# A change to a kernel

A Trainium2 kernel in raw Bass. Each change is traced through the code before it is run; then its result is given, and at the end why.

## The inputs

From the reference program:

~~~python
kernel_name = 'mk_flamingo_gated_d2_seqx_r4_ec4d10'
~~~

The reference program's inputs, by name, type and shape:

~~~text
x: float32 [4, 1024, 256]
ctx_1024: float32 [4, 77, 256]
mask_BxSxS2_bk0: bool [4, 1024, 77]
mask_1x1xSxS2_bk0: bool [1, 1, 1024, 77]
g_xattn: float32 [2]
g_ffn: float32 [2]
L0_xattn_Wq: float32 [256, 256]
L0_xattn_Wk: float32 [256, 256]
L0_xattn_Wv: float32 [256, 256]
L0_ffn_A: float32 [6, 100, 16]
L0_ffn_B: float32 [6, 16, 256]
L0_ffn_w_gate: float32 [256, 6]
L0_ffn_wt_w: float32 [256, 256]
L0_ffn_wt_b: float32 [256]
L0_ffn_wd_w: float32 [256, 256]
L0_ffn_wd_b: float32 [256]
L0_ffn_scale: float32 [1]
L1_xattn_Wv: float32 [16, 16]
L1_xattn_Wk: float32 [16, 16]
L1_xattn_Wq: float32 [16, 16]
L1_xattn_Wo: float32 [256, 256]
L1_xattn_bo: float32 [256]
L1_ffn_g_info: float32 [12, 2, 256]
L1_ffn_W_qkv: float32 [256, 768]
L1_ffn_W_proj: float32 [256, 256]
L1_ffn_b_proj: float32 [256]
~~~

## The kernel

This version passes the check below. Parts that the changes do not touch are left out, as marked.

~~~python
from contextlib import ExitStack
import numpy as np
import concourse.bass as bass
from concourse import mybir
F32 = mybir.dt.float32
BF16 = mybir.dt.bfloat16
U8 = mybir.dt.uint8
ALU = mybir.AluOpType
ACT = mybir.ActivationFunctionType
AX = mybir.AxisListType.X
B, S, C = 4, 1024, 256
KX = 77
H, D = 16, 16
E, L, R = 6, 100, 16
REG = 5
P = 128
T = B * S
NT = T // P
NC = T // 512
TB = S // P
UNITS = B * 4
# ... lines 22 to 27 left out
def build_program(nc, ins, out):
    ctx = ExitStack()
    with ctx:
# ... lines 31 to 34 left out
        X = sb("X", [P, NT, C])
# ... lines 36 to 45 left out
        identF = sb("identF", [P, P])
# ... lines 47 to 50 left out
        def bank(i, n=1):
            return ps[:, 512 * i:512 * (i + n)]
        W = sb("W", [P, 4608])
# ... lines 54 to 81 left out
        blk = sb("blk", [P, 8])
# ... lines 83 to 228 left out
            return HALVES.get(m)
        def score_bank1(n):
            return bank(4 + n % 3)
# ... lines 232 to 238 stand in the diff
        V2 = R3[:, :].rearrange("p (u k n) -> p u k n", u=UNITS, k=TB)
        OT2 = R1[:, :].rearrange("p (j b t) -> p j b t", j=2, b=B)
        PB2 = R5[:, 0:3072].bitcast(BF16).rearrange("p (u a j n) -> p u a j n", u=2, a=3, j=2)
# ... lines 242 to 247 left out
        VST = [R5[:, 1024 * n:1024 * n + 1024].rearrange("p (k j d) -> p k j d", k=TB, j=4) for n in range(2)]
# ... lines 249 to 253 left out
        KM = [R4[:, 2048:3072].bitcast(BF16).rearrange("p (j n) -> p j n", j=4),
              KM1[:, :].rearrange("p (j n) -> p j n", j=4)]
        PR = W[:, 0:4096].rearrange("p (u j n) -> p u j n", u=2, j=4)
# ... lines 257 to 267 stand in the diff
        sm2 = sb("sm2", [P, 936])
        qgc = sm2[:, 0:2]
        qg2 = sm2[:, 2:4]
        qgn = sm2[:, 4:6]
        blk32 = sm2[:, 840:872]
        qgb = sm2[:, 872:936].rearrange("p (j g) -> p j g", j=2)
        sums = W[:, 3840:4352]
        BBm = sm2[:, 24:152]
        Rfull = sm2[:, 152:192].rearrange("p (g r) -> p g r", g=8)
        Rsel = sm2[:, 192:197]
        rmask = sm2[:, 200:208]
# ... lines 279 to 285 stand in the diff
        mm2 = sm2[:, 472:474]
        mmr = sm2[0:2, 474:475]
        mmd = sm2[0:2, 476:478]
        ones2 = sm2[0:2, 480:608]
        mmb = sm2[:, 608:610]
        rng = sm2[:, 610:611]
        rrg = sm2[:, 611:612]
        clsT = sm2[:, 612:676].bitcast(BF16)
        onesb = sm2[0:1, 676:708].bitcast(BF16)
        rmx = sm2[:, 708:712]
        rnm = sm2[:, 712:716]
        rden = sm2[:, 716:720]
# ... lines 298 to 304 left out
        s_c2 = sem("class_constants")
        s_qp = sem("qkv_product")
# ... lines 307 to 313 left out
        s_krs = sem("k_residue")
        s_vf = sem("v_copied")
        s_ql = sem("q_part_l")
        s_kl = sem("k_part_l")
        s_qw = [sem(f"q_parts_written{n}") for n in range(2)]
        s_kw2 = [sem(f"k_parts_written{n}") for n in range(2)]
        s_qrr = sem("register_queries_kept")
# ... lines 321 to 329 left out
        s_crl = sem("register_key_row_loaded")
        s_rq = sem("register_scores")
        s_rm = sem("register_chain")
        s_rex = sem("register_probs")
        s_rpt = sem("register_probs_transposed")
        s_rpc = sem("register_probs_copied")
        s_rv = sem("register_values")
        s_rk = sem("register_masked")
        s_rsm = sem("register_summed")
        s_rgn = sem("register_kept")
# ... lines 340 to 351 left out
        s_od2 = [sem(f"out2_sorted{n}") for n in range(2)]
        s_dd2 = [sem(f"out2_factors_moved{n}") for n in range(2)]
        s_nd2 = sem("out2_divided")
        s_vst = sem("values_staged")
        s_vpre = sem("value_stage_preset")
        s_rc2 = sem("reciprocals")
        s_avg = sem("registers_averaged")
        s_out = sem("output_written")
        CLS_DONE = 23
        STACK2_DMAS = 14
# ... lines 362 to 375 stand in the diff
            add_tiles(2)
            PROLOGUE.append(("register transposes", b))
            add_tiles(2)
            PROLOGUE.append(("register values", b))
# ... lines 380 to 385 stand in the diff
        PLAN = [[("tile", n)] for n in range(32)]
        PLAN[2].insert(0, ("rows", 1))
        PLAN[18].insert(0, ("rows", 0))
        PLAN_LAST = [[] for _ in range(32)]
        PLAN_LAST[2].append(("rows", 1))
        PAIRS0 = 33
        TURNS = sum(len(x) for x in PLAN)
        SMALL = [("rows", 1), ("rows", 0)]
        def small_turn(u, what, arg):
            return 2 * u + SMALL.index((what, arg))
        USERS = [("score", n) for n in range(4 * SHIFT)]
        for u in range(UNITS):
            last = u + 1 == UNITS
# ... lines 399 to 415 left out
        def _(sp):
# ... lines 417 to 426 left out
            for i, n in enumerate(("g_xattn", "g_ffn")):
                sp.dma_start(graw[:, 2 * i:2 * i + 2],
                             ins[n].rearrange("(a n) -> a n", a=1).to_broadcast([P, 2])).then_inc(s_g, 16)
# ... lines 430 to 439 left out
            sp.dma_start(fscale, ins["scale"].rearrange("(a n) -> a n", a=1).to_broadcast([P, 1])).then_inc(s_wf, 16)
            sp.dma_start(wo1[:, :, :], ins["wo1T"].rearrange("(j p) n -> p j n", p=P)).then_inc(s_w1, 16)
            sp.dma_start(wproj[:, :, :], ins["wproj"].rearrange("(j p) n -> p j n", p=P)).then_inc(s_w1, 16)
            sp.dma_start(bo1[:, :], ins["bo1"].rearrange("(a n) -> a n", a=1).to_broadcast([P, C])).then_inc(s_w1, 16)
            sp.dma_start(bp2[:, :], ins["bproj"].rearrange("(a n) -> a n", a=1).to_broadcast([P, C])).then_inc(s_w1, 16)
# ... lines 445 to 483 left out
            def write_qk(dst, c, filled, written):
                rows = slice(C * (c // 2), C * (c // 2) + C)
                t = slice(512 * (c % 2), 512 * (c % 2) + 512)
                sp.wait_ge(filled, c + 1)
                for a in range(3):
                    sp.dma_start(dst[a, rows, t].rearrange("(j p) n -> p j n", p=P),
                                 PB2[:, c % 2, a]).then_inc(written[c % 2], 16)
# ... lines 491 to 498 left out
            def load_class_rows(u, j):
                for dst, k in ((QST[j], 0), (KST[j], 2)):
                    sp.dma_start(dst[NEG_ROW:POS_ROW + 1],
                                 CRu[k:k + 2].rearrange("k u t -> u k t")[u].unsqueeze(1)
                                 .to_broadcast([2, 4, S])).then_inc(s_stk[j], 16)
# ... lines 504 to 517 left out
            def load_max_class_rows(u, j):
                src = CRu.rearrange("k u t -> u k t")[u]
                for t in range(2):
                    v = slice(64 * t + CLS_ROW, 64 * t + MROWS)
                    for g in range(2):
                        sp.dma_start(QMP[j][g][v].rearrange("p (j n) -> p j n", j=2),
                                     src[0:2].unsqueeze(1).to_broadcast([2, 2, S])).then_inc(s_mst[j], 16)
                    sp.dma_start(KM[j][v], src[2:4, 512 * t:512 * t + 512].unsqueeze(1)
                                 .to_broadcast([2, 4, 512])).then_inc(s_mst[j], 16)
# ... lines 527 to 531 left out
            for n in range(2):
                sp.wait_ge(s_qw[n], 48 * (NC // 2))
                sp.wait_ge(s_kw2[n], 48)
            sp.wait_ge(s_sim, NC)
            load_max_parts(0, 0)
            for c in range(3, 6):
                write_qk(KP, c, s_kl, s_kw2)
            sp.wait_ge(s_sc2, CLS_DONE)
            for k in (2, 0, 1, 3):
                for b in range(B):
                    row = TB * (B * k + b)
# ... lines 543 to 552 stand in the diff
            sp.wait_ge(s_qp, 3 * NC)
            for n in range(2):
                sp.wait_ge(s_kw2[n], 48 * (NC // 2))
            load_parts(0, 0)
            load_max_stacks(1, 1)
            def store_row(j, half, filled, n, stored):
# ... lines 559 to 561 left out
                sp.dma_start(QST[j][MAX_ROW:MAX_ROW + 1, :, 512 * half:512 * half + 512],
                             MR[half].rearrange("(h q) n -> h (q n)", h=4).unsqueeze(0)).then_inc(s_row[half], 16)
# ... lines 564 to 568 left out
            load_class_rows(1, 1)
            def sort_out(u, half):
# ... lines 571 to 594 stand in the diff
                sp.dma_start(out[c // 2].rearrange("(i p) c -> p i c", p=P)[:, 4 * (c % 2):4 * (c % 2) + 4, :],
                             X[:, 4 * c:4 * c + 4, :]).then_inc(s_out, 16)
            def body_sp(u, j, last=False, load=True):
# ... lines 598 to 611 stand in the diff
                    load_stacks(u + 2, j)
# ... lines 613 to 619 stand in the diff
        @block.gpsimd
        def _(pool):
            pool.memset(identF[:, :], 0.0).then_inc(s_const, 1)
            pool.memset(blk[:, :], 1.0).then_inc(s_const, 1)
# ... lines 624 to 626 left out
            pool.affine_select(out=identF[:, :], in_=identF[:, :], compare_op=ALU.not_equal, fill=1.0,
                               base=0, pattern=[[-1, P]], channel_multiplier=1).then_inc(s_const, 1)
            pool.wait_ge(s_const, 5)
            pool.tensor_copy(identB[:, :], identF[:, :]).then_inc(s_const, 1)
# ... lines 631 to 635 left out
            def ln_rstd(k, batches=range(B)):
                for b in batches:
                    v = slice(TB * b, TB * b + TB)
                    pool.wait_ge(s_ag, B * k + b + 1)
                    pool.tensor_scalar(rstd[:, v], mv[:, v, 1], LN_EPS, None, ALU.add).then_inc(s_rs, 1)
# ... lines 641 to 673 left out
            def max_rows1(m):
# ... lines 675 to 677 left out
                pool.tensor_copy(Xs[m // 2 % 3][SR:SR1, :, 512 * (m % 2):512 * (m % 2) + 512],
                                 mrow1[:, m % 2].unsqueeze(1).to_broadcast([4, 4, 512])).then_inc(s_mrc, 1)
# ... lines 680 to 684 left out
            for m in range(2 * UNITS):
# ... lines 686 to 689 left out
                if m in (20, 23, 26, 29):
# ... lines 691 to 693 left out
                    pool.tensor_tensor(xs, xs, bo1[:, :].unsqueeze(1).to_broadcast([P, TB, C]), ALU.add).then_inc(s_xb, 1)
                    pool.wait_ge(s_xb, b + 1)
            pool.memset(Rfull, 0.0).then_inc(s_c2, 1)
            pool.memset(regm, 0.0).then_inc(s_c2, 1)
            pool.memset(ones2, 1.0).then_inc(s_c2, 1)
            pool.memset(onesb, 1.0).then_inc(s_c2, 1)
            pool.wait_ge(s_c2, 4)
            for q in range(2):
                v = Rfull[64 * q:64 * q + 64]
                pool.affine_select(out=v, in_=v, compare_op=ALU.not_equal, fill=1.0, base=0,
                                   pattern=[[-REG, 8], [-1, REG]], channel_multiplier=1).then_inc(s_c2, 1)
                pool.wait_ge(s_c2, 5 + q)
            for b in range(B):
                pool.memset(regm[0:REG, TB * b:TB * b + 1], 1.0).then_inc(s_c2, 1)
# ... lines 708 to 717 left out
            for c in range(NC):
                pool.wait_ge(s_km, c + 1)
                pool.tensor_tensor(PB2[:, c % 2, 2], resK, PB2[:, c % 2, 1], ALU.subtract).then_inc(s_kl, 1)
            for n in range(2):
                pool.wait_ge(s_kw2[n], 48 * (NC // 2))
# ... lines 723 to 727 left out
            pool.wait_ge(s_vf, NC)
            def stage_values(u, j):
                pool.tensor_copy(VST[j][:, :, :, 0:D].unsqueeze(1),
                                 V2[:, bass.ds(u, 1)].rearrange("p u k (j d) -> p u k j d", j=4)).then_inc(s_vst, 1)
            for j in range(2):
                stage_values(j, j)
            pool.wait_ge(s_vst, 2)
            pool.wait_ge(s_qp, 3 * NC)
# ... lines 736 to 738 left out
            pool.wait_ge(s_gb, 2)
            pool.wait_ge(s_xn, 4 * NC)
# ... lines 741 to 762 stand in the diff
            act.activation(gates[:, :], graw, ACT.Tanh).then_inc(s_gt, 1)
            for n, (dst, i, rows, cols) in enumerate(
# ... lines 765 to 767 left out
                act.copy(dst, bank(i)[0:rows, 0:cols]).then_inc(s_ksc, 1)
# ... lines 769 to 887 left out
            for c in range(NC):
# ... lines 889 to 891 left out
                act.wait_ge(s_qp, c + 1)
# ... lines 893 to 903 left out
            for c in range(NC):
                act.wait_ge(s_qp, NC + 2 * c + 1)
                if c >= 2:
                    act.wait_ge(s_kw2[c % 2], 48 * (c // 2))
# ... lines 908 to 912 left out
                act.wait_ge(s_krs, c + 1)
                act.copy(PB2[:, c % 2, 1], resK).then_inc(s_km, 1)
# ... lines 915 to 920 stand in the diff
                    act.wait_ge(s_rpt, b)
                act.activation(Pn, bank(4, 2), ACT.Exp, bias=rnm[:, b:b + 1], scale=0.25,
                               accum_out=rden[:, b:b + 1]).then_inc(s_rex, 1)
                act.wait_ge(s_rpt, b + 1)
                if b >= 1:
                    act.wait_ge(s_rv, b)
                act.copy(PnT, bank(6, 2).rearrange("p (k n) -> p k n", k=TB)).then_inc(s_rpc, 1)
            act.wait_ge(s_rv, B)
# ... lines 929 to 935 left out
                    act.activation(PR[:, s % 2, h, :], third_bank("score", 64 * u + n), ACT.Exp,
                                   scale=0.25).then_inc(s_sfree, 1)
# ... lines 938 to 944 stand in the diff
                    def between():
                        if s in (0, 8):
# ... lines 947 to 949 left out
                    elif not last:
# ... lines 951 to 959 left out
        def _(pe):
# ... lines 961 to 1277 left out
            def projection(o, kind, c):
# ... lines 1279 to 1283 left out
                mm.then_inc(s_qp, 1)
            def value_projection(c):
                for i in range(4):
                    for j in range(2):
                        mm = pe.matmul(bank(6 + i // 2)[:, C * (i % 2):C * (i % 2) + C],
# ... lines 1289 to 1294 stand in the diff
            pe.wait_ge(s_qc, 7)
            for c in range(NC):
# ... lines 1297 to 1308 left out
            for c in range(NC):
                if c >= 2:
                    pe.wait_ge(s_krs, c - 1)
                else:
# ... lines 1313 to 1318 stand in the diff
                    pe.wait_ge(s_qr, NC)
                else:
                    pe.wait_ge(s_vf, c)
# ... lines 1322 to 1324 left out
                if c == 3:
                    pe.wait_ge(s_sc2, 9)
                    pe.transpose(bank(0)[0:2, 0:P], mm2, identF[:, :]).then_inc(s_cp, 1)
                if c == 4:
                    pe.wait_ge(s_sc2, 11)
                    pe.matmul(bank(1)[:, 0:2], ones2, mmd, start=True, stop=True).then_inc(s_cp, 1)
                if c == 5:
# ... lines 1332 to 1369 stand in the diff
                return bank(2 * ((p + 1) % 2), 2)
            def take_third(what, n):
# ... lines 1372 to 1384 left out
            def max_rows(o, half):
                pe.transpose(o[0:16, 0:P], MX[:, half].rearrange("p j q -> p (j q)"), identF[:, :]).then_inc(s_turn, 1)
# ... lines 1387 to 1404 left out
            def body_pe(u, j, loads, last=False):
                jn = 1 - j
                p = PAIRS0 + 32 * u
                def turns(entries):
                    for what, arg in entries:
                        if what == "tile":
                            max_tile(p + arg, arg, jn)
                        else:
                            o = take_third("small", small_turn(u, what, arg))
                            pe.wait_ge(s_tfree, p + 16 * (1 - arg))
# ... lines 1415 to 1418 left out
                for n, s in enumerate(ORDER):
# ... lines 1420 to 1431 left out
                    else:
                        if s == 1:
                            pe.wait_ge(s_vst, u + 2)
# ... lines 1435 to 1438 left out
                    if last:
                        project2(n)
                if last:
                    values2(u, 15, j)
            def project2(i):
                c, q = i // 4, i % 4
                n = NC + c
                if i == 0:
                    pe.wait_ge(s_tfree, PAIRS0 + 32 * (UNITS - 1))
# ... lines 1448 to 1453 stand in the diff
                for j in range(2):
                    mm = pe.matmul(o, OT2[:, j, c // 2, 512 * (c % 2) + P * q:512 * (c % 2) + P * q + P],
                                   wproj[:, j, :], start=(q % 2 == 0 and j == 0), stop=(j == 1),
                                   skip_group_check=True)
# ... lines 1458 to 1464 stand in the diff
                    register_scores(arg)
                elif what == "register transposes":
                    register_transposes(arg)
                elif what == "register values":
                    register_values(arg)
                elif what == "register sum":
# ... lines 1471 to 1476 stand in the diff
                    else:
                        o = take_pair(n)
                        pe.wait_ge(s_tfree, n)
                        max_rows(o, arg)
# ... lines 1481 to 1484 left out
            pe.wait_ge(s_rgn, B)
# ... lines 1486 to 1489 left out
            pe.wait_ge(s_vst, 1)
# ... lines 1491 to 1497 left out
        def _(dve):
# ... lines 1499 to 1530 left out
            def maximum0(b):
                sc = bank(4 + 2 * (b % 2), 2)[0:KX, :]
                dve.wait_ge(s_s0, b + 1)
                dve.copy_predicated(sc, M0[:, b, :], masked.to_broadcast([KX, S])).then_inc(s_nb0, 1)
                dve.wait_ge(s_nb0, 3 * b + 1)
                dve.tensor_reduce(mx0[:, b:b + 1], sc, AX, ALU.max).then_inc(s_nb0, 1)
# ... lines 1537 to 1544 left out
            def xattn0_batch(b):
# ... lines 1546 to 1550 left out
                for g in range(4):
                    dve.wait_ge(s_o0, 4 * b + g + 1)
                    xs = X[:, TB * b + 2 * g:TB * b + 2 * g + 2, :]
                    dve.tensor_tensor(xs, bank(g).rearrange("p (i c) -> p i c", i=2), xs, ALU.add).then_inc(s_x1, 1)
# ... lines 1555 to 1557 left out
            def gated_ln(c):
                dve.wait_ge(s_xn, NC + c + 1)
                xs = X[:, 4 * c:4 * c + 4, :]
                dve.scalar_tensor_tensor(xs, ln_chunk_buf(c), gates[:, 2:3], xs, ALU.mult, ALU.add).then_inc(s_xg, 1)
# ... lines 1562 to 1566 left out
            for i in range(3):
                dve.tensor_tensor(bd[:, i, :].rearrange("p (g d) -> p g d", g=8),
                                  w16[:, i, :].unsqueeze(1).to_broadcast([P, 8, 16]),
                                  blk[:, :].unsqueeze(2).to_broadcast([P, 8, 16]), ALU.mult).then_inc(s_bd, 1)
# ... lines 1571 to 1573 left out
            dve.tensor_reduce(gmx, G, AX, ALU.max).then_inc(s_gc, 1)
            dve.wait_ge(s_gc, 1)
            dve.tensor_tensor(eq6, G, gmx.unsqueeze(2).to_broadcast([P, NT, E]), ALU.is_equal).then_inc(s_gc, 1)
            dve.wait_ge(s_gc, 2)
            dve.tensor_tensor(eq6, eq6, wtie.unsqueeze(1).to_broadcast([P, NT, E]), ALU.mult).then_inc(s_gc, 1)
            dve.wait_ge(s_gc, 3)
            dve.tensor_reduce(gm2, eq6, AX, ALU.max).then_inc(s_gc, 1)
            dve.wait_ge(s_gc, 4)
            dve.tensor_tensor(eq6, eq6, gm2.unsqueeze(2).to_broadcast([P, NT, E]), ALU.is_equal).then_inc(s_gc, 1)
            dve.wait_ge(s_gc, 5)
            dve.tensor_copy(OH96[:, :, 0:NB16].rearrange("p i (e r) -> p i e r", e=E),
                            eq6.unsqueeze(3).to_broadcast([P, NT, E, R])).then_inc(s_gc, 1)
# ... lines 1586 to 1599 left out
            def attn_sum(c):
                v = slice(4 * c, 4 * c + 4)
                dve.wait_ge(s_ae, c + 1)
                dve.tensor_reduce(asum[:, v, :], attn[:, v, :], AX, ALU.add).then_inc(s_as, 1)
                dve.wait_ge(s_as, c + 1)
                dve.reciprocal(arec[:, v, :], asum[:, v, :]).then_inc(s_ar, 1)
            for c in range(NC):
# ... lines 1607 to 1609 left out
                dve.tensor_reduce(amx[:, v, :], lg, AX, ALU.max, negate=True).then_inc(s_am, 1)
# ... lines 1611 to 1617 left out
            def replace_zeros(c):
# ... lines 1619 to 1625 left out
                dve.tensor_tensor(v, v, z, ALU.add).then_inc(s_z2, 1)
# ... lines 1627 to 1654 left out
            dve.tensor_scalar(mb1, M1u, -1.0, BIG, ALU.add, ALU.mult).then_inc(s_mk1, 1)
            dve.tensor_copy(I4.rearrange("p (j n) -> p j n", j=4),
                            identB[0:KX, 0:KX].unsqueeze(1).to_broadcast([KX, 4, KX])).then_inc(s_mk1, 1)
# ... lines 1658 to 1678 left out
            def normalise1(m):
# ... lines 1680 to 1688 left out
                dve.tensor_tensor(dst.rearrange("p q (j d) -> p q j d", j=4), O[:, :, :, 0:D],
                                  rc1.unsqueeze(3).to_broadcast([P, 4, 4, D]), ALU.mult).then_inc(s_on, 1)
# ... lines 1691 to 1702 left out
            dve.tensor_copy(blk32[:, 0:8], blk[:, :]).then_inc(s_bd, 1)
# ... lines 1704 to 1706 left out
            dve.tensor_copy(BBm.rearrange("p (g d) -> p g d", g=8),
                            blk[:, :].unsqueeze(2).to_broadcast([P, 8, 16])).then_inc(s_qc, 1)
# ... lines 1709 to 1712 left out
            def x3_batch(b):
                for c in (2 * b, 2 * b + 1):
# ... lines 1715 to 1717 left out
                    dve.scalar_tensor_tensor(xs, bank(4 + 2 * (c % 2), 2).rearrange("p (i n) -> p i n", i=4),
                                             gates[:, 1:2], xs, ALU.mult, ALU.add).then_inc(s_x3, 1)
# ... lines 1720 to 1747 left out
            for c in range(NC):
# ... lines 1749 to 1752 left out
                if c % 2 == 0:
                    dve.tensor_copy(QR[:, :, c // 2, :], q[:, :, 0:REG]).then_inc(s_qrr, 1)
# ... lines 1755 to 1772 left out
            def class_chain(c):
                if c == 0:
                    keep_sums(NC - 2)
                    keep_sums(NC - 1)
                    dve.wait_ge(s_c2, 6 + B)
# ... lines 1778 to 1793 left out
                if c == 4:
                    dve.wait_ge(s_cp, 2)
                    link(dve.tensor_copy(mmb, bank(1)[:, 0:2]))
                    link(dve.tensor_tensor(rng, mmb[:, 0:1], mmb[:, 1:2], ALU.add))
                    link(dve.reciprocal(rrg, rng))
                    link(dve.tensor_scalar(simc, simc, mmb[:, 1:2], rrg, ALU.add, ALU.mult))
                    link(dve.tensor_scalar(tmp32, simc, 0.9, None, ALU.is_gt))
                    link(dve.tensor_scalar(simr, regm, -1.0, 1.0, ALU.mult, ALU.add))
                    link(dve.tensor_tensor(tmp32, tmp32, simr, ALU.mult))
                    link(dve.tensor_tensor(cls[:, 1, :], tmp32, regm, ALU.add))
                    link(dve.tensor_scalar(cls[:, 0, :], cls[:, 1, :], -1.0, 1.0, ALU.mult, ALU.add))
                    link(dve.tensor_scalar(cls[:, 2, :], tmp32, -BIG, None, ALU.mult))
                    link(dve.tensor_scalar(cls[:, 3, :], cls[:, 0, :], -BIG, None, ALU.mult))
# ... lines 1807 to 1812 stand in the diff
                dve.tensor_copy(KT[:, :, 512 * c:512 * c + 512], k)
                if c >= 1:
                    dve.wait_ge(s_kl, c)
# ... lines 1816 to 1821 stand in the diff
                b, t = c // 2, 4 * (c % 2)
                for g in range(4):
                    vv = dve.tensor_copy(V2[:, 4 * b + g, t:t + 4, :],
# ... lines 1825 to 1847 stand in the diff
                dve.wait_ge(s_rc2, b + 1)
                dve.wait_ge(s_rv, b + 1)
                if b >= 1:
                    dve.wait_ge(s_rsm, b)
                for j in range(2):
                    v = slice(64 * j, 64 * j + 64)
                    dve.scalar_tensor_tensor(omk[v, j].rearrange("p (g d) -> p g d", g=8),
                                             bank(6)[v, 0:P].rearrange("p (g d) -> p g d", g=8), rrd[v, b:b + 1],
                                             rmask[v].unsqueeze(2).to_broadcast([64, 8, D]), ALU.mult,
                                             ALU.mult).then_inc(s_rk, 1)
            def register_kept(b):
                dve.wait_ge(s_rsm, b + 1)
                dve.tensor_scalar(regT[:, :, b, :], bank(7)[:, 0:2 * REG].rearrange("p (j r) -> p j r", j=2), 0.5,
                                  None, ALU.mult).then_inc(s_rgn, 1)
            def turn_wait(n):
                dve.wait_ge(s_turn, n + 1)
            def reduce_tile(n, p, a):
                half, q, h = a // 16, a // 4 % 4, a % 4
                turn_wait(n)
                dve.tensor_reduce(MX[:, half, h, q:q + 1], bank(2 * ((p + 1) % 2), 2), AX, ALU.max).then_inc(s_tfree, 1)
# ... lines 1868 to 1875 stand in the diff
                if what == "register scores":
                    register_maximum(arg)
                elif what == "register values":
                    register_masked(arg)
                elif what == "register sum":
                    register_kept(arg)
                elif what == "tile":
                    reduce_tile(n, n, arg)
                    n += 1
                elif what == "rows":
                    dve.wait_ge(s_rq, B)
                    rows_turn(n, bank(2 * ((n + 1) % 2)), arg, s_tfree)
                    n += 1
            for i in range(LEAD):
                reduce_tile(n + i, n + i, 32 - LEAD + i)
            def body_dve(u, last=False):
# ... lines 1892 to 1901 stand in the diff
                    n += 1
            def average_registers(batches):
                for j in range(2):
                    o = OT2[:, j, batches, 0:REG]
                    dve.scalar_tensor_tensor(o, o, 0.5, regT[:, j, batches, :], ALU.mult, ALU.add).then_inc(s_avg, 1)
            def x4_chunk(c):
                dve.wait_ge(s_wo, NC + c + 1)
                dve.wait_ge(s_xb, B + c // 2 + 1)
                xs = X[:, 4 * c:4 * c + 4, :]
                dve.scalar_tensor_tensor(xs, bank(2 * (c % 2), 2).rearrange("p (i n) -> p i n", i=4),
# ... lines 1912 to 1930 stand in the diff
    import concourse.bacc as _bacc
    from concourse import mybir as _mybir
# ... lines 1933 to 1973 left out
~~~

## The check

Each version is built for the chip and then run in the instruction-level simulator with its race detector on. The run must end, and the outputs must be finite and agree with the reference within bounds. A version can fail by a data race, a semaphore race, a deadlock, NaN or inf, wrong values, a read of memory that it has not written, or a refusal by the build. The simulator fills memory that was never written with NaN and refuses most reads of bytes that still belong to an earlier tile. The race detector takes semaphore waits and drains, with what follows from them, as order. Queue order serves between TensorE's matmuls and transposes, except in the row-tile case below; on another engine it does not order a compute instruction's write after an earlier compute instruction's read, whatever the distance. It also counts as data races, when nothing orders them, two engines on one PSUM bank and 32-partition quadrant, reads included; two matmuls from different row tiles of one tiling mode into one bank and quadrant; and two Pool instructions in which different Q7 cores both read or both write the same 16 partitions, the cores being counted from each operand's start partition. A wait on an engine's compute instruction covers its earlier compute instructions. Most reads of SBUF or PSUM bytes last written under another tensor's name are refused, padding included.

## Change 1, to the kernel above

~~~diff
--- before.py
+++ after.py
@@ -232,7 +232,8 @@
         QP = nc.dram_tensor("q_parts", (3, B * C, S), BF16).ap()
         KP = nc.dram_tensor("k_parts", (3, B * C, S), BF16).ap()
         MR = nc.dram_tensor("max_rows", (2, 16, P), BF16).ap()
-        DR = nc.dram_tensor("sum_factors", (2, 4 * 512), F32).ap()
+        DN = nc.dram_tensor("sum_rows", (2, 2, 8, 512), F32).ap()
+        DR = nc.dram_tensor("sum_factors", (2, 2, 8, 512), F32).ap()
         CR = nc.dram_tensor("class_rows", (4, B, 4, S), BF16).ap()
         XNT3 = R2[:, :].rearrange("p (j t) -> p j t", j=2)
         KT = R1[:, :].rearrange("p (j t) -> p j t", j=2)
@@ -257,11 +258,12 @@
         XNf = XN[:, :, :, :].rearrange("p u i c -> p (u i c)")
         Oe2 = XNf[:, 0:1024].rearrange("p (u n) -> p u n", u=2)
         Den2 = [W[:, 4096:4608], XNf[:, 1152:1664]]
+        Rd2 = XNf[:, 1664:1728].rearrange("p (u n) -> p u n", u=2)
         mro = XNf[0:16, 1024:1152].bitcast(BF16).rearrange("p (u n) -> p u n", u=2)
         crow = XNf[0:1, 0:2048].bitcast(BF16)
         Pn = W[:, 0:1024]
         PnT = W[:, 1024:2048].rearrange("p (k n) -> p k n", k=TB)
-        Qbd = W[:, 2048:2560].rearrange("p (b j n) -> p b j n", b=B, j=2)
+        Qbd = W[:, 2816:3328].rearrange("p (b j n) -> p b j n", b=B, j=2)
         omk = W[:, 2560:2816].rearrange("p (j n) -> p j n", j=2)
         rn2 = W[:, 2816:3328]
         dt2 = W[:, 3328:3840]
@@ -279,7 +281,6 @@
         regm = sm2[:, 208:240]
         QR = sm2[:, 240:280].rearrange("p (j b r) -> p j b r", j=2, b=B)
         regT = QR
-        Rd2 = sm2[:, 760:792].rearrange("p (u n) -> p u n", u=2)
         simc = sm2[:, 280:312]
         cls = sm2[:, 312:440].rearrange("p (k i) -> p k i", k=4)
         tmp32 = sm2[:, 440:472]
@@ -362,14 +363,13 @@
         QM_ORDER, KM_ORDER, CLS_ROW, MROWS = (0, 0, 1), (0, 1, 0), 48, 50
         MSTACK_DMAS = (12 + 3 * 2 + 4 + 2)
         LEAD = 6
-        PROLOGUE, left = [("register scores", 0)], list(range(32 - LEAD))
+        PROLOGUE, left = [], list(range(32 - LEAD))
         def add_tiles(n):
             for a in left[:n]:
                 PROLOGUE.append(("tile", a))
                 if a == 15:
                     PROLOGUE.append(("rows", 0))
             del left[:n]
-        add_tiles(2)
         for b in range(B):
             if b + 1 < B:
                 PROLOGUE.append(("register scores", b + 1))
@@ -380,6 +380,7 @@
             add_tiles(1)
             PROLOGUE.append(("register sum", b))
             add_tiles(1)
+        add_tiles(2)
         assert not left
         SHIFT = 2
         ORDER = [(n + SHIFT) % 16 for n in range(16)]
@@ -543,10 +544,10 @@
                     sp.dma_start(CR[k, b].rearrange("g (i n) -> i g n", n=P),
                                  clsT[row:row + TB].unsqueeze(1).to_broadcast([TB, 4, P])
                                  ).then_inc(s_clw if k != 2 else s_clw2, 16)
-            write_qk(KP, 6, s_kl, s_kw2)
             sp.wait_ge(s_clw2, 16 * B)
             sp.dma_start(crow.rearrange("p (b t) -> p b t", b=B),
                          CR[2, :, 0, :].unsqueeze(0)).then_inc(s_crl, 16)
+            write_qk(KP, 6, s_kl, s_kw2)
             sp.wait_ge(s_clw, 16 * 3 * B)
             load_max_class_rows(0, 0)
             write_qk(KP, 7, s_kl, s_kw2)
@@ -571,24 +572,24 @@
                 b, rows, j = u // 4, 64 * (u % 2), u // 2 % 2
                 sp.wait_ge(s_oe2, 2 * u + half + 2)
                 for h in range(4):
-                    sp.dma_start(Rd2[32 * h:32 * h + 32, half, :],
-                                 Oe2[32 * h + 16:32 * h + 17, half, :].rearrange("p (a n) -> p a n", a=32)
-                                 ).then_inc(s_od2[half], 16)
-                for h in range(4):
                     v = slice(rows + 16 * h, rows + 16 * h + 16)
                     sp.dma_start(OT2[v, j, b, 512 * half:512 * half + 512],
                                  Oe2[32 * h:32 * h + 16, half, :]).then_inc(s_od2[half], 16)
-            def spread_factors(u, half):
-                rows = 64 * (u % 2)
-                sp.wait_ge(s_rc2, B + 2 * u + half + 1)
-                if u >= 1:
-                    sp.wait_ge(s_dd2[half], 32 * u)
-                sp.dma_start(DR[half].rearrange("(p n) -> p n", p=P), Rd2[:, half, :]).then_inc(s_dd2[half], 16)
-                sp.wait_ge(s_dd2[half], 32 * u + 16)
-                if u >= 2:
-                    sp.wait_ge(s_nd2, 2 * (u - 2) + half + 1)
-                sp.dma_start(Den2[half][rows:rows + 64, :],
-                             DR[half].rearrange("(h n) -> h n", h=4).unsqueeze(1).to_broadcast([4, 16, 512])
+                sp.dma_start(DN[u // 2 % 2, half, 4 * (u % 2):4 * (u % 2) + 4],
+                             Oe2[16:P:32, half, :]).then_inc(s_od2[half], 16)
+            def load_sums(k, half):
+                sp.wait_ge(s_od2[half], 80 * (2 * k + 2))
+                sp.dma_start(Rd2[:, half, :],
+                             DN[k % 2, half].rearrange("g (a n) -> (g a) n", a=16)).then_inc(s_dd2[half], 16)
+            def store_factors(k, half):
+                sp.wait_ge(s_rc2, B + 2 * k + half + 1)
+                sp.dma_start(DR[k % 2, half].rearrange("g (a n) -> (g a) n", a=16),
+                             Rd2[:, half, :]).then_inc(s_dd2[half], 16)
+            def spread_factors(k, half):
+                sp.wait_ge(s_dd2[half], 48 * k + 32)
+                if k >= 1:
+                    sp.wait_ge(s_nd2, 2 * (k - 1) + half + 1)
+                sp.dma_start(Den2[half], DR[k % 2, half].unsqueeze(1).to_broadcast([8, 16, 512])
                              ).then_inc(s_dd2[half], 16)
             def store_out(c):
                 sp.wait_ge(s_x3, NC + c + 1)
@@ -598,14 +599,24 @@
                 store_row(j, 1, s_bfree, small_turn(u, "rows", 1) + 1, u)
                 if load:
                     load_max_stacks(u + 2, j)
-                if u >= 1:
-                    spread_factors(u - 1, 1)
+                if u >= 3 and u % 2 == 1:
+                    for half in range(2):
+                        store_factors((u - 3) // 2, half)
                 sort_out(u, 0)
+                if u >= 2:
+                    for half in range(2):
+                        if u % 2 == 0:
+                            load_sums((u - 2) // 2, half)
+                        else:
+                            spread_factors((u - 3) // 2, half)
                 if not last:
                     store_row(1 - j, 0, s_bfree, small_turn(u, "rows", 0) + 1, u + 1)
-                spread_factors(u, 0)
-                if last:
-                    for c in range(3):
+                else:
+                    load_sums(UNITS // 2 - 1, 0)
+                    store_out(0)
+                    store_factors(UNITS // 2 - 1, 0)
+                    spread_factors(UNITS // 2 - 1, 0)
+                    for c in range(1, 3):
                         store_out(c)
                 if load:
                     sp.wait_ge(s_sco, 64 * (u + 1))
@@ -613,7 +624,9 @@
                 sort_out(u, 1)
             for u in range(UNITS):
                 body_sp(u, u % 2, last=u + 1 == UNITS, load=u + 2 < UNITS)
-            spread_factors(UNITS - 1, 1)
+            load_sums(UNITS // 2 - 1, 1)
+            store_factors(UNITS // 2 - 1, 1)
+            spread_factors(UNITS // 2 - 1, 1)
             for c in range(3, NC):
                 store_out(c)
             sp.wait_ge(s_out, 16 * NC)
@@ -741,22 +754,20 @@
             for b in range(B):
                 xs = X[:, TB * b:TB * b + TB, :]
                 pool.tensor_tensor(xs, xs, bp2[:, :].unsqueeze(1).to_broadcast([P, TB, C]), ALU.add).then_inc(s_xb, 1)
-            def divide_out(u, half):
-                b, rows, j = u // 4, 64 * (u % 2), u // 2 % 2
-                v, n = slice(rows, rows + 64), 2 * u + half
-                pool.wait_ge(s_od2[half], 128 * (u + 1))
-                pool.wait_ge(s_dd2[half], 32 * (u + 1))
-                den = Den2[half][v, :]
-                o = OT2[v, j, b, 512 * half:512 * half + 512]
-                pool.tensor_tensor(o, o, den, ALU.mult).then_inc(s_nd2, 1)
-                pool.wait_ge(s_nd2, n + 1)
+            def divide_out(k, half):
+                pool.wait_ge(s_od2[half], 80 * (2 * k + 2))
+                pool.wait_ge(s_dd2[half], 48 * (k + 1))
+                o = OT2[:, k % 2, k // 2, 512 * half:512 * half + 512]
+                pool.tensor_tensor(o, o, Den2[half], ALU.mult).then_inc(s_nd2, 1)
             for u in range(UNITS):
-                divide_out(u, 0)
+                if u >= 3 and u % 2 == 1:
+                    for half in range(2):
+                        divide_out((u - 3) // 2, half)
                 if u + 2 < UNITS:
                     pool.wait_ge(s_pv2, 2 + 16 * (u + 1))
                     stage_values(u + 2, u % 2)
-                    pool.wait_ge(s_vst, u + 3)
-                divide_out(u, 1)
+            for half in range(2):
+                divide_out(UNITS // 2 - 1, half)
         @block.scalar
         def _(act):
             act.wait_ge(s_g, 32)
@@ -915,6 +926,7 @@
                 if c == 1:
                     act.wait_ge(s_smk, 2 * NC)
                     act.activation(rn2, rn2, ACT.Sqrt).then_inc(s_rp, 1)
+                    act.preload_act_table_set("natural_log_exp_and_others")
             for b in range(B):
                 act.wait_ge(s_rm, 2 * b + 2)
                 if b >= 1:
@@ -938,7 +950,7 @@
             def copy_out2(u, half):
                 act.wait_ge(s_pv2, 16 * u + 8 * half + 10)
                 if u >= 1:
-                    act.wait_ge(s_od2[half], 128 * u)
+                    act.wait_ge(s_od2[half], 80 * u)
                 act.copy(Oe2[:, half, :], bank(7)).then_inc(s_oe2, 1)
             def body_act(u, last=False):
                 for s in ORDER:
@@ -1289,6 +1301,39 @@
                                        XNT3[:, j, 512 * c + P * i:512 * c + P * i + P], wqkv[:, j, 2 * C:3 * C],
                                        start=(i % 2 == 0 and j == 0), stop=(j == 1), skip_group_check=True)
                 mm.then_inc(s_qp, 1)
+            def register_scores(b):
+                if b >= 1:
+                    pe.wait_ge(s_rex, b)
+                for q in range(2):
+                    t = slice(S * b + 512 * q, S * b + 512 * q + 512)
+                    for j in range(2):
+                        o = bank(4 + q)[64 * j:64 * j + 64, :]
+                        pe.matmul(o, Qbd[:, b, j, :], KT[:, j, t], start=True, stop=False)
+                        mm = pe.matmul(o, onesb, crow[:, t], start=False, stop=True)
+                mm.then_inc(s_rq, 1)
+            def register_transposes(b):
+                pe.wait_ge(s_rex, b + 1)
+                if b >= 1:
+                    pe.wait_ge(s_rgn, b)
+                else:
+                    pe.wait_ge(s_vf, NC)
+                for k in range(TB):
+                    mm = pe.transpose(bank(6 + k // 4)[:, P * (k % 4):P * (k % 4) + P], Pn[:, P * k:P * k + P],
+                                      identF[:, :])
+                mm.then_inc(s_rpt, 1)
+            def register_values(b):
+                pe.wait_ge(s_rpc, b + 1)
+                for j in range(2):
+                    for k in range(TB):
+                        mm = pe.matmul(bank(6)[64 * j:64 * j + 64, 0:P], PnT[:, k, 64 * j:64 * j + 64],
+                                       V2[:, 4 * b + 2 * j:4 * b + 2 * j + 2, k, :],
+                                       start=(k == 0), stop=(k == TB - 1))
+                mm.then_inc(s_rv, 1)
+            def register_sum(b):
+                pe.wait_ge(s_rk, 2 * b + 2)
+                for j in range(2):
+                    mm = pe.matmul(bank(7)[:, REG * j:REG * j + REG], omk[:, j, :], Rsel, start=True, stop=True)
+                mm.then_inc(s_rsm, 1)
             transposes3(0)
             pe.wait_ge(s_onc, NC)
             pe.wait_ge(s_wq3, 16)
@@ -1313,6 +1358,11 @@
                     pe.wait_ge(s_xt, NC * 3)
                     pe.wait_ge(s_qr, NC - 1)
                 projection(k_pair(c), 1, c)
+                if c == NC - 1:
+                    pe.wait_ge(s_krs, NC - 1)
+                    pe.wait_ge(s_qrr, B + 3)
+                    pe.wait_ge(s_crl, 16)
+                    register_scores(0)
                 if c == 0:
                     sim_transposes(NC - 2)
                     sim_products(NC - 1)
@@ -1332,38 +1382,6 @@
                     pe.wait_ge(s_sc2, CLS_DONE - 1)
                     pe.transpose(bank(0)[:, 0:P], cls.rearrange("p k i -> p (k i)"), identF[:, :]).then_inc(s_cp, 1)
             pe.wait_ge(s_sc2, CLS_DONE)
-            pe.wait_ge(s_crl, 16)
-            def register_scores(b):
-                if b >= 1:
-                    pe.wait_ge(s_rex, b)
-                for q in range(2):
-                    t = slice(S * b + 512 * q, S * b + 512 * q + 512)
-                    for j in range(2):
-                        o = bank(4 + q)[64 * j:64 * j + 64, :]
-                        pe.matmul(o, Qbd[:, b, j, :], KT[:, j, t], start=True, stop=False)
-                        mm = pe.matmul(o, onesb, crow[:, t], start=False, stop=True)
-                mm.then_inc(s_rq, 1)
-            def register_transposes(b):
-                pe.wait_ge(s_rex, b + 1)
-                if b >= 1:
-                    pe.wait_ge(s_rgn, b)
-                for k in range(TB):
-                    mm = pe.transpose(bank(6 + k // 4)[:, P * (k % 4):P * (k % 4) + P], Pn[:, P * k:P * k + P],
-                                      identF[:, :])
-                mm.then_inc(s_rpt, 1)
-            def register_values(b):
-                pe.wait_ge(s_rpc, b + 1)
-                for j in range(2):
-                    for k in range(TB):
-                        mm = pe.matmul(bank(6)[64 * j:64 * j + 64, 0:P], PnT[:, k, 64 * j:64 * j + 64],
-                                       V2[:, 4 * b + 2 * j:4 * b + 2 * j + 2, k, :],
-                                       start=(k == 0), stop=(k == TB - 1))
-                mm.then_inc(s_rv, 1)
-            def register_sum(b):
-                pe.wait_ge(s_rk, 2 * b + 2)
-                for j in range(2):
-                    mm = pe.matmul(bank(7)[:, REG * j:REG * j + REG], omk[:, j, :], Rsel, start=True, stop=True)
-                mm.then_inc(s_rsm, 1)
             def take_pair(p):
                 if p >= 2:
                     pe.wait_ge(s_tfree, p - 1)
@@ -1448,6 +1466,8 @@
                     pe.wait_ge(s_avg, 2)
                 if i == 4 * (NC - 2):
                     pe.wait_ge(s_avg, 4)
+                if i == 4 * (NC - 1):
+                    pe.wait_ge(s_nd2, UNITS)
                 if q == 0 and c >= 2:
                     pe.wait_ge(s_x3, n - 1)
                 o = bank(2 * (c % 2) + q // 2)[:, C * (q % 2):C * (q % 2) + C]
@@ -1458,7 +1478,6 @@
                 if q == 3:
                     mm.then_inc(s_wo, 1)
             pe.sem_inc(s_pv2, 2)
-            pe.wait_ge(s_qrr, B + 3)
             n = 0
             for what, arg in PROLOGUE:
                 if what == "register scores":
@@ -1471,6 +1490,7 @@
                     register_sum(arg)
                 else:
                     if n == 0:
+                        pe.wait_ge(s_krs, NC)
                         pe.wait_ge(s_mst[0], 16 * MSTACK_DMAS)
                     if what == "tile":
                         max_tile(n, arg, 0)
@@ -1807,6 +1827,22 @@
                 if c == 5:
                     dve.wait_ge(s_cp, 3)
                     link(dve.tensor_copy(clsT, bank(0)[:, 0:P]))
+            def register_operands():
+                dve.memset(W[:, 2560:3328], 0.0).then_inc(s_qrr, 1)
+                dve.wait_ge(s_qrr, B + 1)
+                for j in range(2):
+                    dve.tensor_tensor(Qbd[:, :, j, 0:8 * REG].rearrange("p b (g r) -> p b g r", g=8),
+                                      QR[:, j].unsqueeze(2).to_broadcast([P, B, 8, REG]),
+                                      blk[:, :].unsqueeze(1).unsqueeze(3).to_broadcast([P, B, 8, REG]),
+                                      ALU.mult).then_inc(s_qrr, 1)
+                dve.tensor_reduce(rmask, Rfull, AX, ALU.add).then_inc(s_c2, 1)
+                dve.tensor_reduce(Rsel, Rfull.rearrange("p g r -> p r g"), AX, ALU.add).then_inc(s_c2, 1)
+                dve.wait_ge(s_c2, 8 + B)
+            def register_maximum(b):
+                dve.wait_ge(s_rq, b + 1)
+                dve.tensor_reduce(rmx[:, b:b + 1], bank(4, 2), AX, ALU.max).then_inc(s_rm, 1)
+                dve.wait_ge(s_rm, 2 * b + 1)
+                dve.tensor_scalar(rnm[:, b:b + 1], rmx[:, b:b + 1], -0.25, None, ALU.mult).then_inc(s_rm, 1)
             for c in range(NC):
                 k = k_pair(c).rearrange("p (j t) -> p j t", j=2)
                 dve.wait_ge(s_kh, c + 1)
@@ -1816,6 +1852,8 @@
                 else:
                     dve.wait_ge(s_sim, NC)
                 dve.tensor_tensor(resK, k, PB2[:, c % 2, 0], ALU.subtract).then_inc(s_krs, 1)
+                if c == NC - 1:
+                    register_maximum(0)
                 dve.wait_ge(s_qp, NC + 2 * c + 2)
                 if c == 0:
                     dve.wait_ge(s_ql, NC)
@@ -1825,23 +1863,9 @@
                                          bank(6, 2).rearrange("p (i n) -> p i n", i=4)[:, :, 64 * g:64 * g + 64])
                 vv.then_inc(s_vf, 1)
                 class_chain(c)
+                if c == 5:
+                    register_operands()
             assert ch[0] == CLS_DONE
-            dve.wait_ge(s_qp, 3 * NC)
-            dve.memset(W[:, 2048:2816], 0.0).then_inc(s_qrr, 1)
-            dve.wait_ge(s_qrr, B + 1)
-            for j in range(2):
-                dve.tensor_tensor(Qbd[:, :, j, 0:8 * REG].rearrange("p b (g r) -> p b g r", g=8),
-                                  QR[:, j].unsqueeze(2).to_broadcast([P, B, 8, REG]),
-                                  blk[:, :].unsqueeze(1).unsqueeze(3).to_broadcast([P, B, 8, REG]),
-                                  ALU.mult).then_inc(s_qrr, 1)
-            dve.tensor_reduce(rmask, Rfull, AX, ALU.add).then_inc(s_c2, 1)
-            dve.tensor_reduce(Rsel, Rfull.rearrange("p g r -> p r g"), AX, ALU.add).then_inc(s_c2, 1)
-            dve.wait_ge(s_c2, 8 + B)
-            def register_maximum(b):
-                dve.wait_ge(s_rq, b + 1)
-                dve.tensor_reduce(rmx[:, b:b + 1], bank(4, 2), AX, ALU.max).then_inc(s_rm, 1)
-                dve.wait_ge(s_rm, 2 * b + 1)
-                dve.tensor_scalar(rnm[:, b:b + 1], rmx[:, b:b + 1], -0.25, None, ALU.mult).then_inc(s_rm, 1)
             def register_masked(b):
                 dve.wait_ge(s_rex, b + 1)
                 dve.reciprocal(rrd[:, b:b + 1], rden[:, b:b + 1]).then_inc(s_rc2, 1)
@@ -1868,8 +1892,8 @@
             def rows_turn(n, o, half, free):
                 turn_wait(n)
                 dve.tensor_scalar(mro[:, half, :], o[0:16, 0:P], -1.0, None, ALU.mult).then_inc(free, 1)
-            def invert_sums(u, half):
-                dve.wait_ge(s_od2[half], 128 * (u + 1))
+            def invert_sums(k, half):
+                dve.wait_ge(s_dd2[half], 48 * k + 16)
                 dve.reciprocal(Rd2[:, half, :], Rd2[:, half, :]).then_inc(s_rc2, 1)
             n = 0
             for what, arg in PROLOGUE:
@@ -1892,10 +1916,9 @@
                 n = PAIRS0 + TURNS * u
                 for what, arg in sum(PLAN_LAST if last else PLAN, []):
                     if what == "tile":
-                        if arg == 6 and u >= 1:
-                            invert_sums(u - 1, 1)
-                        if arg == 20:
-                            invert_sums(u, 0)
+                        if arg == 24 and u >= 2 and u % 2 == 0:
+                            for half in range(2):
+                                invert_sums((u - 2) // 2, half)
                         reduce_tile(n, PAIRS0 + 32 * u + arg, arg)
                     else:
                         rows_turn(n, third_bank("small", small_turn(u, what, arg)), arg, s_bfree)
@@ -1912,19 +1935,19 @@
                                          gates[:, 3:4], xs, ALU.mult, ALU.add).then_inc(s_x3, 1)
             for u in range(UNITS):
                 if u + 1 == UNITS:
-                    dve.wait_ge(s_nd2, 8 * (B - 1))
+                    dve.wait_ge(s_nd2, 4 * (B - 1))
                     average_registers(slice(0, B - 1))
                 body_dve(u, last=u + 1 == UNITS)
             x4_chunk(0)
-            invert_sums(UNITS - 2, 1)
-            invert_sums(UNITS - 1, 0)
+            invert_sums(UNITS // 2 - 1, 0)
             for c in range(1, 3):
                 x4_chunk(c)
-            invert_sums(UNITS - 1, 1)
-            x4_chunk(3)
-            dve.wait_ge(s_nd2, 2 * UNITS)
+            dve.wait_ge(s_nd2, UNITS - 1)
             average_registers(slice(B - 1, B))
-            for c in range(4, NC):
+            for c in range(3, 5):
+                x4_chunk(c)
+            invert_sums(UNITS // 2 - 1, 1)
+            for c in range(5, NC):
                 x4_chunk(c)
 def kernel(**inputs):
     import numpy as _np
~~~

### Trace

1. Hunks in order.
 - DRAM: `DN` is new and `DR` grows to (2,2,8,512).
 - `Rd2` moves from sm2 to XNf[1664:1728]. `Qbd` moves to W[2816:3328], over `rn2`.
 - `PROLOGUE` loses its leading score entry and its first two tiles. Two tiles go to the end.
 - SP: `write_qk(KP, 6)` moves below the crow load.
 - SP: `sort_out` issues five DMAs per half on s_od2. `load_sums`, `store_factors` and `spread_factors` each put one DMA on s_dd2[half] per pair k.
 - SP: `body_sp` and its tail are reordered.
 - Pool: `divide_out` works per pair, and two self waits go.
 - ACT: a table preload is added and the copy_out2 count becomes 80*u.
 - PE: the register functions move up, and `register_scores(0)` enters the K loop at c=7. New waits are s_krs NC and s_nd2 UNITS.
 - DVE: `register_operands` runs after c=5 and `register_maximum(0)` at c=7. `invert_sums` is per pair, and the tail is reordered.

2. Shapes. One half of a pair has 8 heads x 512 = 4096 factors = 128 x 32, which fits `Rd2[:, half, :]`. `"g (a n) -> (g a) n", a=16` gives 128 x 32. `Oe2[16:P:32]` names partitions 16, 48, 80 and 112, the rows the old loop took one by one. The step is in dim 0. The broadcast [8,16,512] fills 128 partitions of Den2. Head 4*(u%2)+h lands on partitions 64*(u%2)+16h, which equals `v` in sort_out. `OT2[:, k % 2, k // 2, ...]` matches j = u//2%2 and b = u//4. Values are right.

3. XNf space. mro is 1024:1152, Den2[1] is 1152:1664 and Rd2 is 1664:1728, so they are disjoint. crow covers 0:2048 of partition 0, but Rd2 is first loaded at u=2, behind s_oe2 copies that follow every register score. Each Rd2 is written by load_sums before invert_sums reads it.

4. W space. The memset covers 2560:3328, that is omk and Qbd. rn2 serves the sum and class calculation, and operands are built after `class_chain(5)`. Some readers of rn2 are left out. omk and Qbd no longer overlap each other, and PnT ends at 2048.

5. Does `register_scores(0)` hit a live bank? It writes banks 4 and 5 after `pe.wait_ge(s_krs, NC - 1)`, so k_pair(6) has been released. The body of k_pair is left out. The wait value agrees with banks 4-5 belonging to c=6 and the other pair to c=7, and the new `s_krs, NC` before the first tile guards the other pair. register_transposes(0) takes banks 6-7 after `s_vf, NC`. KT columns 0:1024 come from c=0 and 1, and s_krs of 7 is a later DVE increment than those copies.

6. Does the K loop deadlock at c=7? PE needs s_qrr B+3 = 7: one memset plus two Qbd products on top of four QR copies, all by c=5. s_crl needs SP past CLS_DONE, which DVE reaches in class_chain(5). SP no longer holds crow behind write_qk 6. ACT at c=7 needs s_kw2[1] >= 144, the write of c=5, issued before the CLS_DONE wait. DVE waits for s_rq after issuing s_krs 8. No cycle.

7. s_od2 counts. Each u adds (4+1)*16 = 80 per half. load_sums(0) waits for 160, load_sums(7) for 1280. At u=2, sort_out(2,0) is issued before load_sums(0,0) waits for 160. Can its increments fill that count early? copy_out2(2,0) waits for `80 * u` = 160 before it writes Oe2, and sort_out(2,0) waits on that copy. The 160 is therefore complete beforehand. Closed.

8. s_dd2 counts. Load brings 48k+16, store 48k+32, spread 48k+48. invert_sums waits for 48k+16, spread for 48k+32, and divide_out for 48(k+1). store_factors(k) follows s_rc2, which DVE raises only after 48k+16, so load and store are separated. spread(k) waits for the store to finish. What separates load_sums(k+1) from spread(k)? The old first DMA had `if u >= 1: sp.wait_ge(s_dd2[half], 32 * u)`, and that line is removed. load_sums waits only on s_od2.

9. Last trip, u=15, half 0. s_dd2[0] stands at 48*6+32 = 320. SP issues sort_out(15,0), then spread_factors(6,0), aiming at 336, then spread_factors(6,1), then in the `else` branch load_sums(7,0). Its only wait is s_od2[0] >= 1280, met by sort_out(15,0), which was issued before the spread. Nothing there follows completion of spread(6,0). Both DMAs can be in flight on s_dd2[0].
 Pool in divide_out(6,0) waits for 336. Partial increments of spread(6,0) and of load_sums(7,0) can sum to 16, or the load alone can give it. The Trainium skill's DMA page says completion is not FIFO per issuing engine, and that two DMAs in flight sharing a semaphore can pass a wait before the first has landed. Pool would then read Den2[0] while it is being written.

10. Could another chain supply the order? store_factors(7,0) is later than load_sums(7,0). s_nd2 of divide 6 is waited on by spread(7), also later. DVE's s_nd2 wait of 12 covers k up to 5 only. In a middle trip, spread(0) at u=3 and load_sums(1) at u=4: stage_values(5) follows divide_out(0) on Pool, but PE needs that stage only at s==1, the end of unit 4, while sort_out(4,0) depends on the first half. The visible lines give no order there either. The u=15 case has none at all by position.

11. Other reuse. DR[k%2] is rewritten by store(k+2); spread(k+1) waited on s_nd2 of divide(k), so its reader is done. DN[k%2] is reloaded after spread(k-2) saw the load finished. Rd2 is overwritten by load(k+1) after spread(k) saw store(k) done. Den2 is rewritten after `s_nd2, 2*(k-1)+half+1`. Data accesses are guarded apart from the Pool read in step 9.

12. Liveness. invert_sums(0) at tile 24 of unit 2 needs load_sums(0), which follows half 0 of unit 2; values for that half come well before step 12. At the end, divide(7,0) gives s_nd2 = 15, averaging runs, and chunks 3 and 4 proceed. invert_sums(7,1) follows sort_out(15,1). divide(7,1) gives 16 and PE goes on at i=28. s_nd2 12 = 4*(B-1) covers k 0..5, batches 0..2. No hang.

13. Removed Pool waits: successive divisions touch different OT2 parts, and each restage of a VST buffer sits behind s_pv2 from PE, which had waited on s_vst.

14. Weighing: layout, counts and liveness close. The open place is s_dd2: divide_out's 48(k+1) can be met by load_sums(k+1) instead of spread(k), most plainly at u=15. Its first report is expected as a semaphore race, with the Den2 data race as a consequence. Remaining doubt lies in the left-out lines and in how the detector treats same-queue DMA increments.

Verdict before the run: it fails with a semaphore race (chance of passing: 30 in 100).

### Result

The version failed with a semaphore race.

~~~text
SemaphoreRace: SP (I-710) increments semaphore 248:out2_factors_moved0 from 48 to 64 and is not ordered after Pool (I-1824)'s wait for it >= 48, which can be met by SP (I-647) (incremented it to 48) and also by this update: on hardware the wait may pass after either.
~~~

## Trying a fix

Steps 8 and 9 found it. The Pool wait of 48 is `divide_out(0, 0)`, met by `spread_factors(0, 0)`; the update from 48 to 64 is `load_sums(1, 0)`. Each next load, in both halves, must follow the finished spread, so the wait belongs in `load_sums`.

~~~diff
--- before.py
+++ after.py
@@ -579,4 +579,6 @@
                              Oe2[16:P:32, half, :]).then_inc(s_od2[half], 16)
             def load_sums(k, half):
+                if k >= 1:
+                    sp.wait_ge(s_dd2[half], 48 * k)
                 sp.wait_ge(s_od2[half], 80 * (2 * k + 2))
                 sp.dma_start(Rd2[:, half, :],
~~~

With SP waiting for 48*k, the increments of `load_sums(k)` come after all those that `divide_out(k-1)` counts, in both halves and at u=15. The spread is issued earlier on SP and needs nothing later, so no cycle appears. The count per pair stays 48. The main doubt is a second fault hidden so far, most likely in the reuse of `rn2` or W, where some readers are left out. Chance of passing: 76 in 100.

The patched version passed the check.

The pass confirms that waiting for the finished spread closes the race and that the forecast's second fault, in `rn2` or W, did not show in this check; the patched version was not run on a chip. It is a cure: only the DMAs of pair k-1 and of earlier pairs can now meet the wait for 48*k in `divide_out(k-1)`, in both halves. A load ordered after Pool's wait would also have been safe. Given up is the overlap of `spread_factors(k-1)` with `load_sums(k)`; at u=15, SP also holds `store_out(0)` behind that wait.

## Why change 1 failed

By the checker's rule, an increment that a wait did not count is safe when it is ordered after the wait, or after the increments that the wait counted. The load had neither order. Before the change, `sp.wait_ge(s_dd2[half], 32 * u)` stood before the first DMA of each round after the first and gave the second one.

The `s_nd2` wait in `spread_factors` guards Den2, but it stands two increments too late to order the load. Issue order on SP is not completion order: as the Trainium skill's DMA page says, two DMAs in flight sharing one semaphore can fill each other's count.

The checker asks for proven order. On a chip, step 9's case, with spread and load possibly in flight together, could let Pool read Den2[0] before it has landed; no run shows that harm.

The trace in hindsight. The verdict before the run was right. Steps 8 and 9 decided it: the removed `32 * u` wait, and a load bound only by s_od2. The message names the first instance, where step 9 took the last trip; step 10 had named k=0 and k=1 as open too.

Recounted: s_od2 160 and 1280, s_dd2 320 then 336, s_nd2 12, 15 and 16 all hold. A wording of step 4 is false: it says that omk and Qbd "no longer overlap each other", but the old `Qbd` at W[2048:2560] did not overlap `omk` at W[2560:2816] either. Step 1's list of new PE waits leaves out `s_krs, NC - 1` and the `s_vf, NC` of `register_transposes(0)`, which step 5 uses. Step 11's reason for DR does not hold in change 1: `s_nd2` of divide(k) does not show that spread(k) is done, because load_sums(k+1) can help to meet that division's wait. DR is guarded all the same, since `invert_sums(k+1)` waits for 48*(k+1)+16, which needs both DMAs in full, and the later stores follow it. The verdict does not rest on these points.

Steps 4 and 5 rested on left-out readers of rn2 and the body of k_pair; step 12's "come well before" was timing by estimate. The patched version shares those parts and passed, so they hold for this check. The doubt about same-queue DMA increments is settled: SP issue order ordered the load neither after Pool's wait nor after the spread's increments. The Den2 data race, named as a consequence, was not reported in either run.

To carry over. When several DMAs of a round share one counting semaphore, check for each wait that every increment it does not count, the next round's first one included, is ordered after the wait or after the increments that the wait counts.
